# A change to a kernel

A Trainium2 kernel in Tile. Each change is traced through the code before it is run; then its result is given, and at the end why.

## The inputs

From the reference program:

~~~python
kernel_name = 'mk_macaron_d1_jaxref_r4_f99b67'
~~~

The reference program's inputs, by name, type and shape:

~~~text
L0_attn_x: float32 [4, 1024, 512]
L0_attn_Wq: float32 [512, 512]
L0_attn_bq: float32 [512]
L0_attn_Wk: float32 [128, 512]
L0_attn_bk: float32 [128]
L0_attn_Wv: float32 [128, 512]
L0_attn_bv: float32 [128]
L0_attn_Wo: float32 [512, 512]
L0_attn_bo: float32 [512]
L0_ffn_w_gate_up: float32 [4096, 512]
L0_ffn_w_proj: float32 [512, 2048]
~~~

## The kernel

This version passes the check below. Parts that the changes do not touch are left out, as marked.

~~~python
from contextlib import ExitStack
import numpy as np
import concourse.bass as bass
import concourse.tile as tile
from concourse import mybir
from concourse._compat import with_exitstack
from concourse.masks import make_identity
F32 = mybir.dt.float32
BF16 = mybir.dt.bfloat16
F32R = mybir.dt.float32r
AF = mybir.ActivationFunctionType
ALU = mybir.AluOpType
AX = mybir.AxisListType
PSUM = bass.MemoryType.PSUM
DRAM = bass.MemoryType.DRAM
P = 128
D = 512
H = 2048
HQ, HKV, HD = 32, 8, 16
G = HQ // HKV
SLOT = 32
W = 256
GROUP = 64
# ... lines 24 to 26 left out
DC = D // P
HC = H // P
@with_exitstack
def tile_macaron_block(
# ... lines 31 to 35 left out
    wk: bass.AP,
    bk: bass.AP,
    wv: bass.AP,
    bv: bass.AP,
    wo: bass.AP,
    bo: bass.AP,
    w_gate_up: bass.AP,
    w_proj: bass.AP,
    cos: bass.AP,
    sin: bass.AP,
    out: bass.AP,
):
    nc = tc.nc
    B, T, _ = x.shape
    NT = T // P
# ... lines 51 to 57 stand in the diff
    ident16 = const.tile([P, P], BF16, name="ident16")
    nc.vector.tensor_copy(ident16, ident)
    ones = const.tile([P, 1], F32, name="ones")
    nc.gpsimd.memset(ones, 1.0)
    mhalf = const.tile([P, 4], F32, name="mhalf")
    nc.gpsimd.memset(mhalf, -0.5)
    dram = ctx.enter_context(tc.tile_pool(name="dram", bufs=1, space=DRAM))
    d_w = dram.tile([5, P, DC, W], F32, name="d_w")
    ones_r = const.tile([P, P], F32R, name="ones_r")
    nc.vector.tensor_copy(ones_r, ones.to_broadcast([P, P]))
    d_guT = dram.tile([HC, 2, P, D], BF16, name="d_guT")
# ... lines 69 to 79 stand in the diff
        return streamed.tile([P, DC, P], BF16, tag="g16", name=name)
    def widen(t, name):
# ... lines 82 to 153 stand in the diff
        n = len(tiles)
        mv = small.tile([P, n, 2], F32, tag="mv", name=f"mv_{label}")
        for i, t in enumerate(tiles):
            st = small.tile([P, 6], F32, tag="st", name=f"st_{label}_{i}")
            nc.vector.bn_stats(st, t)
            nc.vector.bn_aggr(mv[:, i, :], st)
        var = small.tile([P, n], F32, tag="var", name=f"var_{label}")
        nc.vector.tensor_scalar(var, mv[:, :, 1], LN_EPS, None, ALU.add)
        rstd = small.tile([P, n], F32, tag="rstd", name=f"rstd_{label}")
        inverse_root(rstd, var, n)
        return mv, rstd
    def normal_rows(tiles, label, pool, tag, bufs=1, scales=None):
        mv, rstd = scales or normal_scales(tiles, label)
        for i, t in enumerate(tiles):
            xn = pool.tile([P, D], F32, tag=tag, name=f"xn_{label}_{i}", bufs=bufs)
            nc.vector.tensor_scalar(
                xn, t, mv[:, i, 0:1], rstd[:, i : i + 1], ALU.subtract, ALU.mult
            )
            yield xn
    def turned(xn, label, ps, tag, dst, low=None, bufs=None):
        pt = ps.tile([P, DC, P], F32, tag=tag, name=f"pxn_{label}", bufs=bufs)
        for c in range(DC):
            nc.tensor.transpose(pt[:, c, :], xn[:, c * P : (c + 1) * P], ident)
        nc.scalar.copy(dst, pt)
# ... lines 178 to 203 stand in the diff
            self.fetch(n + self.AHEAD, part)
        def tiles(self, k, some=range(4)):
            b, tb, _ = self.blocks[k]
            return [xt[b, tb * 4 + i] for i in some]
        def normalize(self, k, some, rows, ps, tag, bufs=1, scales=None, banks=None):
            if k not in self.inputs:
                pool = self.wp if k % 2 else self.even
                self.inputs[k] = [
                    pool.tile([P, DC, 512], F32R, tag=n, name=f"{n}_{self.label}_{k}", bufs=1)
                    for n in ("xT", "xL")
                ]
            xT, xL = self.inputs[k]
            label = f"{self.label}_{k}_{some[0]}"
            made = normal_rows(self.tiles(k, some), label, rows, "xn", bufs, scales)
            for i, xn in zip(some, made):
                cut = slice(i * P, (i + 1) * P)
                yield lambda xn=xn, i=i, cut=cut: turned(
                    xn, f"{label}_{i}", ps, tag, xT[:, :, cut], xL[:, :, cut], banks
                )
        def hidden(self, k, hc):
            wp, ps, label = self.wp, self.ps, f"{self.label}_{k}_{hc}"
            n = self.order.index((k, hc))
            gu = []
            for part in range(2):
                self.widen(n + 1, part)
                pg = ps.tile([P, 512], F32, tag="gu", name=f"gu_{label}_{part}")
# ... lines 230 to 238 left out
                gu.append(pg)
                if part == 0:
                    sg = wp.tile([P, 512], F32, tag="sg", name=f"sg_{label}", bufs=1)
                    nc.scalar.activation(sg, pg, AF.Silu)
            h = wp.tile([P, 512], F32, tag="h", name=f"h_{label}")
            nc.vector.tensor_tensor(h, sg, gu[1], ALU.mult)
            if hc == 0:
                acc = wp.tile([P, 512], F32, tag="acc", name=f"acc_{label}")
                nc.gpsimd.tensor_tensor(acc, h, h, ALU.mult)
                self.accs[k] = [acc]
            else:
                acc = self.accs[k][0]
                sq = wp.tile([P, 512], F32, tag="sq", name=f"sq_{label}", bufs=1)
                nc.gpsimd.tensor_tensor(sq, h, h, ALU.mult)
                if (k, hc) == self.order[-1]:
# ... lines 254 to 262 stand in the diff
        def project(self, k, hc, parts, some):
            if hc == 0 and 0 in some:
                self.pos[k] = [
                    self.ps.tile([P, D], F32, tag="po", name=f"po_{self.label}_{k}_{i}")
                    for i in range(4)
                ]
            for i in some:
                for n, h in enumerate(parts):
                    nc.tensor.matmul(
                        self.pos[k][i],
                        lhsT=h[:, i * P : (i + 1) * P],
                        rhs=w_pT[hc],
                        start=(hc == 0 and n == 0),
                        stop=(hc == HC - 1 and n == 1),
                    )
        def factors(self, k):
            label = f"{self.label}_{k}"
            pq = self.ps.tile([P, 4], F32, tag="gu", name=f"pq_{label}")
            for i in range(4):
                for n, acc in enumerate(self.accs[k]):
                    nc.tensor.matmul(
                        pq[:, i : i + 1],
                        lhsT=acc[:, i * P : (i + 1) * P],
                        rhs=ones,
                        start=(n == 0),
                        stop=(n == len(self.accs[k]) - 1),
                    )
            ms = small.tile([P, 4], F32, tag="ms", name=f"ms_{label}")
            nc.vector.tensor_scalar(ms, pq, 1.0 / H, RMS_EPS, ALU.mult, ALU.add)
            inv = small.tile([P, 4], F32, tag="inv", name=f"inv_{label}")
            inverse_root(inv, ms, 4)
            half = small.tile([P, 4], F32, tag="half", name=f"half_{label}")
            nc.vector.tensor_scalar(half, inv, 0.5, None, ALU.mult)
            return half
# ... lines 297 to 302 stand in the diff
                )
                if which == "z":
                    at = (tb * 4 + i) * P
                    nc.sync.dma_start(out[b, at : at + P, :], t)
                    if new is not None:
                        nb, ntb = new
                        self.later.append((2 + i, lambda i=i: load_x(nb, ntb * 4 + i)))
        def run(self):
            with tc.tile_pool(name=f"f{self.label}", bufs=2, reuse_waits="tile") as wp, tc.tile_pool(
# ... lines 312 to 330 stand in the diff
            due = []
# ... lines 332 to 344 stand in the diff
                    rest()
                if self.beside is not None:
                    self.beside(self.ps, (n - self.begin) / (last - 1 - self.begin))
                if behind is not None:
                    self.project(*behind, [2, 3])
                    if behind[1] == HC - 1:
                        self.end(behind[0], self.factors(behind[0]))
                if n < last:
                    rest()
                if k + 1 < len(self.blocks) and 4 <= hc < 12 and hc % 2 == 0:
                    for turn in self.normalize(k + 1, [hc // 2 - 2], self.wp, self.ps, "gu"):
                        self.later.append((hc + 1, turn))
                for step in [step for step in self.later if step[0] == hc]:
                    self.later.remove(step)
                    step[1]()
            for i in range(4):
                for behind in due:
                    self.project(*behind, [i])
                if i == 1:
                    half = self.factors(k)
# ... lines 365 to 370 stand in the diff
            self.issued, self.allowed, self.over, self.at = 0, 0, set(), {}
            self.pieces, self.slow = [], False
        def load(self, upto=None):
            if upto is not None:
                self.allowed = max(self.allowed, self.order.index(upto) + 1)
            while self.issued < self.allowed:
                n = self.issued
                if n >= 4 and self.order[n - 4] not in self.over:
                    return
                key = self.order[n]
                name = "_".join(map(str, key))
                tiles = [
                    self.pool.tile([P, T], F32R, tag=t, name=f"{t}_{name}") for t in ("p0", "p1", "p2")
                ]
                self.at[key] = tiles
                self.issued += 1
                self.pieces += LOADERS[key[0]](key, tiles)
                if not self.slow:
                    self.rest()
# ... lines 390 to 392 left out
        def rest(self):
            while self.pieces:
                self.piece()
# ... lines 396 to 399 left out
        _, b, g = key
        q, k = at[b].d_q, at[b].d_k
        sources = [q[g * G * HD : (g + 1) * G * HD].rearrange("m r t -> (m r) t")]
        for part in range(2):
# ... lines 404 to 409 left out
    def load_weights(n):
        def load(key, tiles):
            pieces = [
                lambda t=t, i=i: nc.sync.dma_start(
                    t.bitcast(F32), d_w[i].rearrange("p c k -> p (c k)")
                )
                for t, i in zip(tiles, range(*n))
            ]
            def tables():
                t = tiles[2].bitcast(F32)
                for src, at, m in ((bq, 0, D), (bk, D, KV), (bv, D + KV, KV)):
                    nc.sync.dma_start(t[:, at : at + m], src.partition_broadcast(P))
                for src, at in ((cos, D + 2 * KV), (sin, D + 2 * KV + NT * HD)):
                    nc.sync.dma_start(t[:, at : at + NT * HD], src.rearrange("p i d -> p (i d)"))
            return pieces + ([tables] if n[0] == 3 and key[1] < B else [])
# ... lines 425 to 433 left out
    def attention_input_output(new, old, then):
        n_in = B if new is None else new.b
        with tc.tile_pool(name=f"ai{n_in}", bufs=1, reuse_waits="tile") as wp, tc.tile_pool(
            name=f"aip{n_in}", bufs=1, space=PSUM, reuse_waits="tile"
# ... lines 438 to 451 left out
    def output(old, put, then, wp, ps):
        for i in range(6):
            put(i, range(DC - 1))
        while old.after:
            old.after.pop(0)()
        for i in range(4):
            put(i, range(DC - 1, DC))
        scales = normal_scales(then.tiles(0), "last")
        for i in range(4, 6):
            put(i, range(DC - 1, DC))
        put(6, range(DC))
        turns = list(then.normalize(0, range(4), wp, ps, "pt", 4, scales, 2))
        turns[0]()
        turns[1]()
        put(7, range(DC))
        turns[2]()
        turns[3]()
    def input_output(new, old, put, then, wp, ps):
        turn = None
# ... lines 471 to 478 stand in the diff
                new.rotate(n - 2)
            scales = new.scales(n + 1) if n + 1 < NT else None
            after = normal_scales(then.tiles(0, [n - 5]), f"f_{new.b}_{n}") if 5 <= n < 9 else None
            if n >= 2:
                new.rotated_sum(n - 2)
            if scales is not None:
                new.normalize(n + 1, wp, scales)
# ... lines 486 to 496 stand in the diff
                old.after.pop(0)()
        places.done(("in", new.b))
        places.load(("m", new.b, 0))
        if put is not None:
            for i in (6, 7):
                put(i, range(DC))
    class Attention:
        STEPS = NB * NT
        ITEMS = NT * 2
        TOTAL = HKV * ITEMS * G
        READY = (HKV - 1) * STEPS - 4
        FIRST = 3
        EARLY = (3 * ITEMS - 1) * G
        def __init__(self, b):
            self.b = b
            self.d_q = dram.tile([D, 2, T], F32, tag="d_q", name=f"d_q_{b}", bufs=2)
            self.d_k = dram.tile([2, KV, 2, T], F32, tag="d_k", name=f"d_k_{b}", bufs=2)
            self.d_o = dram.tile([HQ, 2, HD, T], F32, tag="d_o", name=f"d_o_{b}", bufs=2)
            self.aT, self.after, self.when = {}, [], 0
            self.counts, self.turns = [0] * G, [0] * HKV
            self.pm, self.mT, self.mrows = {}, {}, {}
            self.early_rows = None
            self.rows, self.xTs, self.made = {}, {}, {}
            self.turning = []
        def weights_in(self):
            aux = places.at["out", self.b][2].bitcast(F32)
            b_qkv = aux[:, : D + 2 * KV]
            tables = (
                aux[:, at : at + NT * HD].rearrange("p (i d) -> p i d", d=HD)
                for at in (D + 2 * KV, D + 2 * KV + NT * HD)
            )
            return (places.at["in", self.b], b_qkv, *tables)
        def scales(self, i):
            if i == 0 and self.early_rows is not None:
                return None
            return normal_scales([xt[self.b, i]], f"a_{self.b}_{i}")
        def normalize(self, i, wp, scales):
            if scales is None:
# ... lines 535 to 541 stand in the diff
            self.xTs[i] = wp.tile([P, DC, P], F32, tag="axT", name=f"axT_{label}", bufs=2)
            turned(self.rows.pop(i), label, ps, "pt", self.xTs[i])
        def project(self, i, ps):
            pq = ps.tile([P, D], F32, tag="pq", name=f"pq_{self.b}_{i}", bufs=2)
            pkv = ps.tile([P, 2 * KV], F32, tag="pkv", name=f"pkv_{self.b}_{i}")
            for pd, w in zip((pq[:, :W], pq[:, W:], pkv), self.weights_in()[0]):
                for c in range(DC):
                    nc.tensor.matmul(
                        pd,
                        lhsT=self.xTs[i][:, c, :],
                        rhs=w.bitcast(F32)[:, c * W : (c + 1) * W],
                        start=(c == 0),
                        stop=(c == DC - 1),
                    )
            self.made[i] = pq, pkv
# ... lines 557 to 582 left out
        def turn(self, i, wp, ps):
            b, qr = self.b, self.temporary(i)[3]
            at = slice(i * P, (i + 1) * P)
            pt = ps.tile([P, DC, P], F32, tag="pqT", name=f"pqT_{b}_{i}")
# ... lines 587 to 590 left out
            high = wp.tile([P, DC + 1, P], F32R, tag="high", name=f"qh_{b}_{i}")
            low = wp.tile([P, DC + 1, P], F32R, tag="low", name=f"ql_{b}_{i}")
# ... lines 593 to 643 left out
        def maxima(self, j, ps, bufs, passes):
            g, n = divmod(self.counts[j], self.ITEMS)
            self.counts[j] += 1
            i, half = divmod(n, 2)
# ... lines 648 to 663 left out
            def end():
                nc.vector.tensor_reduce(pm[:, i, j, half : half + 1], s, AX.X, ALU.max)
                self.turns[g] += 1
                if self.turns[g] == G * self.ITEMS:
                    self.subtract_maxima(g, ps, bufs)
                    places.done(("m", self.b, g))
            passes.append(step)
            return end
        def subtract_maxima(self, g, ps, bufs):
# ... lines 673 to 683 left out
            def turn():
                pt = ps.tile([P, 512], F32, tag=tag, name=f"pmT_{b}_{g}", bufs=bufs)
                nc.tensor.transpose(pt[:rows, :P], mst.rearrange("p j r i -> p (j r i)"), ident)
                mrow = small.tile([rows, P], F32R, tag="mrow", name=f"mrow_{b}_{g}", bufs=2)
                nc.vector.tensor_copy(mrow, pt[:rows, :P])
                self.mT[g] = dram.tile([rows, P], F32, tag="d_m", name=f"d_m_{b}_{g}", bufs=HKV)
                nc.gpsimd.dma_start(self.mT[g], mrow.bitcast(F32))
                if g == 0:
                    self.maxima_in(g, ring, 1)
# ... lines 693 to 716 left out
        def heads(self, keep):
            b = self.b
            with tc.tile_pool(name=f"ac{b}", bufs=2, reuse_waits="tile") as wp, tc.tile_pool(
                name=f"acp{b}", bufs=1, space=PSUM, reuse_waits="tile"
            ) as ps, tc.manual_schedule():
                self.run(keep, wp, ps)
        def run(self, keep, wp, ps):
            b = self.b
            o = None
            def scores(g, qh, kc, pair, passes):
# ... lines 727 to 742 left out
                def end():
                    nc.scalar.activation(w, s, AF.Exp, scale=1.0 / HD**0.5)
# ... lines 745 to 774 left out
            for n in range(HKV * self.STEPS):
# ... lines 776 to 786 left out
                turn = self.turning.pop(0) if self.turning else None
# ... lines 788 to 791 left out
                for pair, heads in zip((first, 1 - first), sides):
                    passes, beside = [], []
# ... lines 794 to 798 left out
                    together(passes, ends, beside, late=pair != first)
                if late is not None:
                    weigh(*late)
                if turn is not None:
                    turn()
                late = g, qh, kc, es
            weigh(*late)
            places.done(("s", b, HKV - 2))
            places.done(("s", b, HKV - 1))
    def together(passes, ends, beside=(), late=False):
        for part in range(3):
            for step in passes:
                step(part)
            for step in beside:
                if part >= late:
# ... lines 814 to 832 stand in the diff
        places.order += [(kind, b) for kind in ("in", "out", "t1", "t2")]
        places.order += [("m", b, 0), ("m", b, 1), ("m", b, 2), ("s", b, 0)]
        for g in range(Attention.FIRST, HKV):
            places.order += [("m", b, g), ("s", b, g - Attention.FIRST + 1)]
        places.order += [("s", b, g) for g in range(HKV - Attention.FIRST + 1, HKV)]
    places.order.append(("out", B))
    a, z = ([(b, tb, which) for b in range(B) for tb in range(NB)] for which in "az")
    a = a[NB:]
    blocks = []
    for b in range(B):
        n = 2 * NB - 1
        late = [t for t in z if t[0] < b][:n]
        need = [t for t in a if t[0] <= b + 1]
        late = late[: n - len(need)]
        early = a[: n - len(late)]
        a, z = a[len(early) :], z[len(late) :]
        blocks.append(late + early)
    blocks.append(z)
    def stage(b):
        return FeedForward(
            blocks[b],
            f"{b}",
            beside=at[b].early if b < B else None,
# ... lines 856 to 861 stand in the diff
        then.run()
        with tc.tile_pool(name=f"out{b}", bufs=1, side="right", reuse_waits="tile") as keep:
            at[b].heads(keep)
            then = stage(b + 1)
            attention_input_output(at[b + 1] if b + 1 < B else None, at[b], then)
    then.run()
def rope_tables(t):
    f = np.float32
    inv = f(1.0) / f(ROPE_BASE) ** (np.arange(0, HD, 2, dtype=f) / f(HD))
    ang = np.arange(t, dtype=f)[:, None] * inv[None, :].astype(f)
    c, s = np.cos(ang), np.sin(ang)
    tables = np.concatenate([c, c], 1), np.concatenate([-s, s], 1)
    return [
        np.ascontiguousarray(a.astype(f).reshape(t // P, P, HD).transpose(1, 0, 2)) for a in tables
# ... lines 876 to 889 left out
def kernel(**inputs):
# ... lines 891 to 896 left out
    args = [
        nc.dram_tensor(n, a.shape, mybir.dt.from_np(a.dtype), kind="ExternalInput").ap()
        for n, a in arrays.items()
    ]
    args.append(nc.dram_tensor("out_0_dram", shape, F32, kind="ExternalOutput").ap())
# ... lines 902 to 905 left out
~~~

## The check

Each version is built for the chip and then run in the instruction-level simulator with its race detector on. The run must end, and the outputs must be finite and agree with the reference within bounds. A version can fail by a data race, a semaphore race, a deadlock, NaN or inf, wrong values, a read of memory that it has not written, or a refusal by the build. The simulator fills memory that was never written with NaN and refuses most reads of bytes that still belong to an earlier tile. Tile gives a tile its slot at its first write; tiles of one tag take their slots in the order in which the code first writes them, while other ready work may be reordered; a deadlock over slots is found when the kernel is built.

## Change 1, to the kernel above

~~~diff
--- before.py
+++ after.py
@@ -51,7 +51,7 @@
     NB = T // 512
     KV = HKV * HD
     const = ctx.enter_context(tc.tile_pool(name="const", bufs=1))
-    xpool = ctx.enter_context(tc.tile_pool(name="xpool", bufs=(2 * NB + 1) * 4))
+    xpool = ctx.enter_context(tc.tile_pool(name="xpool", bufs=4))
     small = ctx.enter_context(tc.tile_pool(name="small", bufs=4))
     ident = const.tile([P, P], F32, name="ident")
     make_identity(nc, ident)
@@ -69,11 +69,10 @@
     w_pT = [const.tile([P, D], F32R, name=f"w_pT{c}") for c in range(HC)]
     streamed = ctx.enter_context(tc.tile_pool(name="streamed", bufs=6))
     widened = ctx.enter_context(tc.tile_pool(name="widened", bufs=3))
-    vs = const.tile([P, NT, HKV, SLOT], F32, name="vs")
-    nc.gpsimd.memset(vs[:, :, :, HD:], 1.0)
     xt = {}
+    slots = {(n // NB, n % NB): n for n in range(2 * NB + 1)}
     def load_x(b, i):
-        t = xpool.tile([P, D], F32, tag="x", name=f"x_{b}_{i}")
+        t = xpool.tile([P, D], F32, tag=f"x{slots[b, i // 4]}", name=f"x_{b}_{i}")
         nc.sync.dma_start(t, x[b, i * P : (i + 1) * P, :])
         xt[b, i] = t
     def narrow_tile(name):
@@ -82,72 +81,6 @@
         w = widened.tile([P, DC, P], F32R, tag="guT", name=name)
         nc.scalar.copy(w, t)
         return w
-    def ternary_weights(hc, wp, ps):
-        w = wp.tile([P, 12, P], F32, tag="w", name=f"w_{hc}")
-        r = slice(hc * P, (hc + 1) * P)
-        ru = slice(H + hc * P, H + (hc + 1) * P)
-        nc.sync.dma_start(w[:, 0:4, :], w_gate_up[r, :].rearrange("p (c k) -> p c k", k=P))
-        nc.sync.dma_start(w[:, 4:8, :], w_gate_up[ru, :].rearrange("p (c k) -> p c k", k=P))
-        nc.sync.dma_start(w[:, 8:12, :], w_proj[:, r].rearrange("(c p) k -> p c k", p=P))
-        n = 12 * P
-        ng = n // GROUP
-        def sixteen(name, bufs=1):
-            return wp.tile([P, n], BF16, tag=name, name=f"{name}_{hc}", bufs=bufs)
-        wb = sixteen("wb", 2)
-        nc.scalar.copy(wb, w.rearrange("p c k -> p (c k)"))
-        mean = small.tile([P, ng], F32, tag="wmean", name=f"wmean_{hc}")
-        nc.vector.tensor_reduce(
-            mean, wb.rearrange("p (a k) -> p a k", k=GROUP), AX.X, ALU.add, apply_absolute_value=True
-        )
-        scale = small.tile([P, ng], BF16, tag="wscale", name=f"wscale_{hc}")
-        nc.vector.tensor_scalar(scale, mean, 1.0 / GROUP, 1e-8, ALU.mult, ALU.max)
-        wide = sixteen("wide")
-        nc.scalar.copy(
-            wide.rearrange("p (a k) -> p a k", k=GROUP),
-            scale.unsqueeze(2).to_broadcast([P, ng, GROUP]),
-        )
-        bits = mybir.dt.uint16
-        double = sixteen("double")
-        nc.vector.tensor_scalar(double.bitcast(bits), wb.bitcast(bits), 0x7FFF, None, ALU.bitwise_and)
-        nc.vector.tensor_scalar(double, double, 2.0, None, ALU.mult)
-        mask = double
-        nc.vector.tensor_tensor(mask, double, wide, ALU.is_gt)
-        q = sixteen("wq", 2)
-        nc.vector.tensor_scalar(q.bitcast(bits), wb.bitcast(bits), 0x8000, None, ALU.bitwise_and)
-        nc.vector.tensor_tensor(q.bitcast(bits), q.bitcast(bits), wide.bitcast(bits), ALU.bitwise_or)
-        nc.vector.tensor_tensor(q, q, wb, ALU.subtract)
-        nc.vector.tensor_tensor(q, q, wb, ALU.add)
-        nc.vector.tensor_tensor(q, q, mask, ALU.mult)
-        w_guT = []
-        for part in range(3):
-            pt = ps.tile([P, DC, P], BF16, tag="gu", name=f"pw_{hc}_{part}")
-            for c in range(DC):
-                at = (part * DC + c) * P
-                nc.tensor.transpose(pt[:, c, :], q[:, at : at + P], ident16)
-            if part < 2:
-                w16 = wp.tile([P, DC, P], BF16, tag="w16", name=f"w16_{hc}_{part}", bufs=2)
-                nc.scalar.copy(w16, pt)
-                nc.sync.dma_start(d_guT[hc, part], w16.rearrange("p c k -> p (c k)"))
-                w_guT.append(widen(w16, f"guT_{hc}_{part}"))
-            else:
-                nc.scalar.copy(w_pT[hc].rearrange("p (c k) -> p c k", k=P), pt)
-        return w_guT
-    def attention_weights(n, wp, ps):
-        src, at, r = [
-            *[(wq, 0, r) for r in range(DC)],
-            (wk, D, 0),
-            (wv, D + KV, 0),
-            *[(wo, D + 2 * KV, r) for r in range(DC)],
-        ][n]
-        w = wp.tile([P, D], F32, tag="wa", name=f"wa_{n}")
-        nc.sync.dma_start(w, src[r * P : (r + 1) * P, :])
-        pt = ps.tile([P, DC, P], F32, tag="gu", name=f"pwa_{n}")
-        for c in range(DC):
-            nc.tensor.transpose(pt[:, c, :], w[:, c * P : (c + 1) * P], ident)
-        wT = wp.tile([P, DC, P], F32, tag="waT", name=f"waT_{n}")
-        nc.scalar.copy(wT, pt)
-        i, at = divmod(at + r * P, W)
-        nc.sync.dma_start(d_w[i, :, :, at : at + P], wT)
     def inverse_root(dst, src, n):
         nc.gpsimd.tensor_tensor(dst, src, mhalf[:, :n], ALU.pow)
     def normal_scales(tiles, label):
@@ -178,26 +111,22 @@
         if low is not None:
             nc.vector.tensor_tensor(low, pt, dst.bitcast(F32), ALU.subtract)
     class FeedForward:
-        AHEAD = 3
-        def __init__(self, blocks, label, prepare=None, beside=None, begin=1):
-            self.blocks, self.label, self.prepare, self.beside = blocks, label, prepare, beside
-            self.begin = begin
-            self.lag = 1 if prepare is not None else 2
+        AHEAD, LAG = 3, 2
+        def __init__(self, blocks, label, beside=None, begin=1):
+            self.blocks, self.label, self.beside, self.begin = blocks, label, beside, begin
             self.order = [(k, hc) for k in range(len(blocks)) for hc in range(HC)]
             self.inputs, self.pos, self.accs, self.weights = {}, {}, {}, {}
             self.narrow = {}
             self.later = []
             self.first = tc.tile_pool(name=f"x{label}", bufs=1, reuse_waits="tile")
             self.even = self.first.__enter__()
-        def fetched(self, n):
-            return n < len(self.order) and (self.prepare is None or self.order[n][0] > 0)
         def fetch(self, n, part):
-            if self.fetched(n):
+            if n < len(self.order):
                 k, hc = self.order[n]
                 t = self.narrow[n, part] = narrow_tile(f"g16_{self.label}_{k}_{hc}_{part}")
                 nc.sync.dma_start(t.rearrange("p c k -> p (c k)"), d_guT[hc, part])
         def widen(self, n, part):
-            if self.fetched(n):
+            if n < len(self.order):
                 k, hc = self.order[n]
                 w = widen(self.narrow.pop((n, part)), f"guT_{self.label}_{k}_{hc}_{part}")
                 self.weights.setdefault((k, hc), []).append(w)
@@ -254,9 +183,9 @@
                     self.accs[k].append(sq)
                 else:
                     nc.gpsimd.tensor_tensor(acc, acc, sq, ALU.add)
-            high = wp.tile([P, 512], F32R, tag="high", name=f"high_{label}", bufs=self.lag + 1)
+            high = wp.tile([P, 512], F32R, tag="high", name=f"high_{label}", bufs=self.LAG + 1)
             nc.scalar.copy(high, h)
-            low = wp.tile([P, 512], F32R, tag="low", name=f"low_{label}", bufs=self.lag + 1)
+            low = wp.tile([P, 512], F32R, tag="low", name=f"low_{label}", bufs=self.LAG + 1)
             return (high, low), lambda: nc.vector.tensor_tensor(
                 low, h, high.bitcast(F32), ALU.subtract
             )
@@ -297,6 +226,8 @@
         def end(self, k, half):
             b, tb, which = self.blocks[k]
             new = waiting.pop(0) if which == "z" and waiting else None
+            if new is not None:
+                slots[new] = slots[b, tb]
             for i, t in enumerate(self.tiles(k)):
                 nc.vector.scalar_tensor_tensor(
                     t, self.pos[k][i], half[:, i : i + 1], t, ALU.mult, ALU.add
@@ -312,19 +243,13 @@
                 name=f"fp{self.label}", bufs=4, space=PSUM, reuse_waits="tile"
             ) as ps:
                 self.wp, self.ps = wp, ps
-                if 0 not in self.inputs:
-                    for turn in self.normalize(0, [0, 1, 2, 3], wp, ps, "gu"):
-                        turn()
-                if self.prepare is not None:
+                with tc.manual_schedule():
+                    if self.beside is not None:
+                        places.slow = True
                     self.chunks()
-                else:
-                    with tc.manual_schedule():
-                        if self.beside is not None:
-                            places.slow = True
-                        self.chunks()
-                        if self.beside is not None:
-                            places.slow = False
-                            places.rest()
+                    if self.beside is not None:
+                        places.slow = False
+                        places.rest()
             self.first.__exit__(None, None, None)
         def chunks(self):
             last = len(self.order) - 1
@@ -332,13 +257,9 @@
             for n, (k, hc) in enumerate(self.order):
                 if self.beside is not None:
                     places.piece()
-                if self.prepare is not None:
-                    made = self.prepare(k, hc, self.ps)
-                    if made is not None:
-                        self.weights[k, hc] = made
                 parts, rest = self.hidden(k, hc)
                 due.append((k, hc, parts))
-                behind = due.pop(0) if len(due) > self.lag else None
+                behind = due.pop(0) if len(due) > self.LAG else None
                 if behind is not None:
                     self.project(*behind, [0, 1])
                 if n == last:
@@ -365,6 +286,285 @@
             self.end(k, half)
             for _, step in self.later:
                 step()
+    class First(FeedForward):
+        def groups(self):
+            self.kept = tc.tile_pool(name="kept", bufs=1)
+            self.banks = tc.tile_pool(name="fp0a", bufs=4, space=PSUM)
+            self.keep, self.ps = self.kept.__enter__(), self.banks.__enter__()
+            self.w, self.wb, self.wide, self.twice, self.q = {}, {}, {}, {}, {}
+            self.sg, self.made, self.units, self.parts = {}, {}, {}, {}
+            for n in range(4):
+                self.pos.setdefault(0, []).append(
+                    self.ps.tile([P, D], F32, tag="po", name=f"po_0a_0_{n}")
+                )
+            with tc.tile_pool(name="f0a", bufs=1) as wp, tc.tile_pool(name="wstage", bufs=1) as stage:
+                self.wp, self.stage = wp, stage
+                with tc.manual_schedule():
+                    self.begin_groups()
+                    for i in range(HC + 2):
+                        self.group(i)
+                    self.end(0, self.factors(0))
+        def projection(self):
+            with tc.manual_schedule():
+                for c in range(2):
+                    self.split(c)
+                    self.parts[1, c][1]()
+                for c in range(HC):
+                    if c + 2 < HC:
+                        self.split(c + 2)
+                    self.project(1, c, self.parts[1, c][0], [0, 1])
+                    self.project(1, c, self.parts[1, c][0], [2, 3])
+                    if c + 2 < HC:
+                        self.parts[1, c + 2][1]()
+                    if 6 <= c < 10:
+                        load_x(2, c - 6)
+                    if c == HC - 2:
+                        half = self.factors(1)
+                self.end(1, half)
+            self.banks.__exit__(None, None, None)
+            self.kept.__exit__(None, None, None)
+            self.first.__exit__(None, None, None)
+        ALL = ((0, 12),)
+        def load(self, hc):
+            if hc >= HC:
+                return
+            w = self.stage.tile([P, 12, P], F32, tag="w", name=f"w_{hc}")
+            r = slice(hc * P, (hc + 1) * P)
+            ru = slice(H + hc * P, H + (hc + 1) * P)
+            nc.sync.dma_start(w[:, 0:4, :], w_gate_up[r, :].rearrange("p (c k) -> p c k", k=P))
+            nc.sync.dma_start(w[:, 4:8, :], w_gate_up[ru, :].rearrange("p (c k) -> p c k", k=P))
+            nc.sync.dma_start(w[:, 8:12, :], w_proj[:, r].rearrange("(c p) k -> p c k", p=P))
+            self.w[hc] = w
+        def sixteen(self, name, hc, bufs=1):
+            return self.stage.tile([P, 12 * P], BF16, tag=name, name=f"{name}_{hc}", bufs=bufs)
+        def cast(self, hc, some=ALL):
+            if hc < HC:
+                if hc not in self.wb:
+                    self.wb[hc] = self.sixteen("wb", hc, 3)
+                for a, z in some:
+                    nc.scalar.copy(
+                        self.wb[hc][:, a * P : z * P],
+                        self.w[hc][:, a:z, :].rearrange("p c k -> p (c k)"),
+                    )
+        def double(self, hc, some=ALL):
+            if hc < HC:
+                if hc not in self.twice:
+                    self.twice[hc] = self.sixteen("twice", hc, 2)
+                for a, z in some:
+                    at = slice(a * P, z * P)
+                    nc.scalar.activation(self.twice[hc][:, at], self.wb[hc][:, at], AF.Abs, scale=2.0)
+        def scales(self, hc, some=ALL):
+            steps = []
+            for a, z in some if hc < HC else ():
+                ng = (z - a) * P // GROUP
+                at = slice(a * P, z * P)
+                by_group = self.wb[hc][:, at].rearrange("p (a k) -> p a k", k=GROUP)
+                mean = small.tile([P, ng], F32, tag="wmean", name=f"wmean_{hc}_{a}")
+                nc.vector.tensor_reduce(mean, by_group, AX.X, ALU.add, apply_absolute_value=True)
+                scale = small.tile([P, ng], BF16, tag="wscale", name=f"wscale_{hc}_{a}")
+                nc.vector.tensor_scalar(scale, mean, 1.0 / GROUP, 1e-8, ALU.mult, ALU.max)
+                def widen(scale=scale, at=at, ng=ng):
+                    if hc not in self.wide:
+                        self.wide[hc] = self.sixteen("wide", hc)
+                    nc.scalar.copy(
+                        self.wide[hc][:, at].rearrange("p (a k) -> p a k", k=GROUP),
+                        scale.unsqueeze(2).to_broadcast([P, ng, GROUP]),
+                    )
+                steps.append(widen)
+            return steps
+        def signs(self, hc, some=ALL):
+            bits = mybir.dt.uint16
+            for a, z in some if hc < HC else ():
+                if hc not in self.q:
+                    self.q[hc] = self.sixteen("wq", hc)
+                at = slice(a * P, z * P)
+                wide, mask, wb, q = (
+                    t[hc][:, at] for t in (self.wide, self.twice, self.wb, self.q)
+                )
+                nc.vector.tensor_tensor(mask, mask, wide, ALU.is_gt)
+                nc.vector.tensor_scalar(q.bitcast(bits), wb.bitcast(bits), 0x8000, None, ALU.bitwise_and)
+                nc.vector.tensor_tensor(
+                    q.bitcast(bits), q.bitcast(bits), wide.bitcast(bits), ALU.bitwise_or
+                )
+        def quantize(self, hc, some=ALL):
+            for a, z in some if hc < HC else ():
+                at = slice(a * P, z * P)
+                mask, wb, q = (t[hc][:, at] for t in (self.twice, self.wb, self.q))
+                nc.vector.tensor_tensor(q, q, wb, ALU.subtract)
+                nc.vector.tensor_tensor(q, q, wb, ALU.add)
+                nc.vector.tensor_tensor(q, q, mask, ALU.mult)
+        def transpose(self, hc, part):
+            pt = self.ps.tile([P, DC, P], BF16, tag="gu", name=f"pw_{hc}_{part}")
+            for c in range(DC):
+                at = (part * DC + c) * P
+                nc.tensor.transpose(pt[:, c, :], self.q[hc][:, at : at + P], ident16)
+            if part == 2:
+                nc.scalar.copy(w_pT[hc].rearrange("p (c k) -> p c k", k=P), pt)
+                return
+            name = f"guT_{hc}_{part}"
+            w = (widened.tile if part else self.stage.tile)(
+                [P, DC, P], F32R, tag="guT", name=name, bufs=3
+            )
+            nc.scalar.copy(w, pt)
+            w16 = narrow_tile(f"g16_{hc}_{part}")
+            nc.gpsimd.tensor_copy(w16, w.bitcast(F32))
+            nc.sync.dma_start(d_guT[hc, part], w16.rearrange("p c k -> p (c k)"))
+            for k in range(2):
+                self.weights.setdefault((k, hc), []).append(w)
+        def attention_weights(self, n):
+            src, at, r = [
+                *[(wq, 0, r) for r in range(DC)],
+                (wk, D, 0),
+                (wv, D + KV, 0),
+                *[(wo, D + 2 * KV, r) for r in range(DC)],
+            ][n]
+            w = self.wp.tile([P, D], F32, tag="xn", name=f"wa_{n}", bufs=4)
+            nc.sync.dma_start(w, src[r * P : (r + 1) * P, :])
+            def turn():
+                pt = self.ps.tile([P, DC, P], F32, tag="gu", name=f"pwa_{n}")
+                for c in range(DC):
+                    nc.tensor.transpose(pt[:, c, :], w[:, c * P : (c + 1) * P], ident)
+                wT = self.wp.tile([P, DC, P], F32, tag="xn", name=f"waT_{n}", bufs=4)
+                nc.scalar.copy(wT, pt)
+                i, col = divmod(at + r * P, W)
+                nc.sync.dma_start(d_w[i, :, :, col : col + P], wT)
+            return turn
+        def product(self, k, hc, part):
+            pg = self.ps.tile([P, 512], F32, tag="gu", name=f"gu_0a_{k}_{hc}_{part}")
+            for c in range(DC):
+                for low, xp in enumerate(self.inputs[k]):
+                    nc.tensor.matmul(
+                        pg,
+                        lhsT=self.weights[k, hc][part][:, c, :],
+                        rhs=xp[:, c, :],
+                        start=(c == 0 and low == 0),
+                        stop=(c == DC - 1 and low == 1),
+                    )
+            if part == 0:
+                sg = self.sg[k, hc] = self.wp.tile([P, 512], F32, tag="sg", name=f"sg_0a_{k}_{hc}")
+                nc.scalar.activation(sg, pg, AF.Silu)
+            else:
+                self.made[k, hc] = pg
+        def start(self, k, hc):
+            for part in range(2):
+                self.product(k, hc, part)
+        def finish(self, k, hc):
+            if (k, hc) not in self.made:
+                return
+            name = f"h_0a_{k}_{hc}"
+            if k == 0:
+                h = self.wp.tile([P, 512], F32, tag="h", name=name, bufs=2)
+            elif hc < 4:
+                h = xpool.tile([P, 512], F32, tag=f"x{2 * NB}", name=name)
+            else:
+                h = self.keep.tile([P, 512], F32, tag="h", name=name, bufs=HC - 4)
+            nc.vector.tensor_tensor(h, self.sg.pop((k, hc)), self.made.pop((k, hc)), ALU.mult)
+            self.units[k, hc] = h
+        def halves(self, k, hc, engine):
+            h = self.units[k, hc]
+            high, low = (
+                self.keep.tile([P, 512], F32R, tag=n, name=f"{n}_0a_{k}_{hc}", bufs=self.LAG + 1)
+                for n in ("high", "low")
+            )
+            nc.scalar.copy(high, h)
+            self.parts[k, hc] = (high, low), lambda: engine.tensor_tensor(
+                low, h, high.bitcast(F32), ALU.subtract
+            )
+        def tally(self, k, hc, square):
+            h = self.units.pop((k, hc))
+            if hc == 0:
+                acc = self.keep.tile([P, 512], F32, tag="acc", name=f"acc_0a_{k}", bufs=1)
+                self.accs[k] = [acc]
+                square(acc, h)
+            else:
+                acc = self.accs[k][0]
+                sq = self.keep.tile([P, 512], F32, tag="sq", name=f"sq_0a_{k}_{hc}")
+                square(sq, h)
+                nc.gpsimd.tensor_tensor(acc, acc, sq, ALU.add)
+        def split(self, hc):
+            self.halves(1, hc, nc.vector)
+            self.tally(1, hc, nc.scalar.square)
+        def begin_groups(self):
+            thirds = [((a, a + 4),) for a in (0, 4, 8)]
+            for i in range(4):
+                load_x(0, i)
+            self.load(0)
+            for i in range(4, NT):
+                load_x(0, i)
+            for third in thirds:
+                self.cast(0, third)
+            self.load(1)
+            self.double(0, thirds[0])
+            scales = normal_scales(self.tiles(0), "0a_0")
+            for widen in self.scales(0, thirds[0]):
+                widen()
+            turns = list(self.normalize(0, range(4), self.wp, self.ps, "gu", 4, scales))
+            self.signs(0, thirds[0])
+            self.quantize(0, thirds[0])
+            for turn in turns:
+                turn()
+            steps = self.scales(0, thirds[1])
+            self.double(0, thirds[1])
+            steps[0]()
+            self.transpose(0, 0)
+            self.product(0, 0, 0)
+            self.signs(0, thirds[1])
+            self.quantize(0, thirds[1])
+            steps = self.scales(0, thirds[2])
+            self.double(0, thirds[2])
+            steps[0]()
+            self.transpose(0, 1)
+            self.cast(1)
+            self.load(2)
+            self.double(1)
+            self.product(0, 0, 1)
+            self.signs(0, thirds[2])
+            self.quantize(0, thirds[2])
+            self.transpose(0, 2)
+            self.cast(2)
+            self.load(3)
+            for widen in self.scales(1):
+                widen()
+        def group(self, i):
+            self.finish(0, i - 1)
+            if 2 <= i:
+                for some in ([0, 1], [2, 3]):
+                    self.project(0, i - 2, self.parts[0, i - 2][0], some)
+            if 1 <= i <= HC:
+                self.halves(0, i - 1, nc.gpsimd)
+                self.parts[0, i - 1][1]()
+                self.tally(0, i - 1, lambda dst, h: nc.gpsimd.tensor_tensor(dst, h, h, ALU.mult))
+            if 1 <= i < HC:
+                for part in range(3):
+                    self.transpose(i, part)
+            steps = self.scales(i + 2)
+            if i < 2:
+                if i > 0:
+                    self.start(0, i)
+                some = [2 * i, 2 * i + 1]
+                scales = normal_scales(self.tiles(1, some), f"0a_1_{i}")
+                self.signs(i + 1)
+                for turn in self.normalize(1, some, self.wp, self.ps, "gu", 4, scales):
+                    turn()
+            else:
+                self.start(1, i - 2)
+                self.signs(i + 1)
+            if 5 <= i < 15:
+                turn = self.attention_weights(i - 5)
+            self.cast(i + 3)
+            self.load(i + 4)
+            self.double(i + 2)
+            for widen in steps:
+                widen()
+            if i >= 2:
+                self.finish(1, i - 2)
+            if 2 <= i < HC:
+                self.start(0, i)
+            self.quantize(i + 1)
+            if 5 <= i < 15:
+                turn()
+            if 2 <= i < 2 + NT:
+                load_x(1, i - 2)
     class Places:
         def __init__(self, pool):
             self.pool, self.order = pool, []
@@ -471,8 +671,6 @@
         for n in range(NT + 2):
             if n == 0:
                 new.normalize(0, wp, new.scales(0))
-            if n < NT:
-                new.turn_in(n, wp, ps)
             if 1 <= n <= NT:
                 new.project(n - 1, ps)
             if n >= 2:
@@ -486,11 +684,13 @@
             behind, turn = turn, None
             if after is not None:
                 (turn,) = then.normalize(0, [n - 5], wp, ps, "pt", 2, after)
+            if behind is not None:
+                behind()
             if put is not None:
                 for i in {3: (0, 1), 4: (2,), 5: (3,), 8: (4,), 9: (5,)}.get(n, ()):
                     put(i, range(DC))
-            if behind is not None:
-                behind()
+            if n < NT:
+                new.turn_in(n, wp, ps)
             if n >= 2:
                 new.turn(n - 2, wp, ps)
             if put is not None and 1 <= n < 3:
@@ -535,7 +735,7 @@
                 self.rows[i] = self.early_rows
             else:
                 (self.rows[i],) = normal_rows(
-                    [xt[self.b, i]], f"a_{self.b}_{i}", wp, "xa", 1, scales
+                    [xt[self.b, i]], f"a_{self.b}_{i}", wp, "xa", 2, scales
                 )
         def turn_in(self, i, wp, ps):
             label = f"a_{self.b}_{i}"
@@ -814,19 +1014,12 @@
                     step(part - late)
         for end in ends:
             end()
-    waiting = [(b, tb) for b in range(B) for tb in range(NB)]
-    for _ in range(2 * NB + 1):
-        b, tb = waiting.pop(0)
-        for i in range(4):
-            load_x(b, tb * 4 + i)
-    with tc.tile_pool(name="wstage", bufs=2) as stage:
-        def prepare(k, hc, ps):
-            if k == 0:
-                return ternary_weights(hc, stage, ps)
-            if 2 <= hc < 12:
-                attention_weights(hc - 2, stage, ps)
-        FeedForward([(0, tb, "a") for tb in range(NB)], "0a", prepare=prepare).run()
+    waiting = [(b, tb) for b in range(B) for tb in range(NB)][2 * NB + 1 :]
+    first = First([(0, tb, "a") for tb in range(NB)], "0a")
+    first.groups()
     ring = ctx.enter_context(tc.tile_pool(name="ring", bufs=4, side="right"))
+    vs = ring.tile([P, NT, HKV, SLOT], F32, tag="vs", name="vs", bufs=1)
+    nc.gpsimd.memset(vs[:, :, :, HD:], 1.0)
     places = Places(ring)
     at = [Attention(b) for b in range(B)]
     for b in range(B):
@@ -856,6 +1049,7 @@
             begin=1 if b > 0 else 4,
         )
     places.load(("t2", 0))
+    first.projection()
     then = stage(0)
     attention_input_output(at[0], None, then)
     for b in range(B):
~~~

### Trace

1. The hunks in order.
 - xpool goes to bufs=4 with one tag per block, `x{slots[...]}`.
 - `vs` leaves const; the two weight helpers leave.
 - FeedForward loses `prepare` and `lag`; `end` sets `slots[new]`; `run` and `chunks` lose the first-block branches.
 - New class `First`: pools x0a, kept, fp0a (PSUM tags po and gu), f0a, wstage; writes `w_pT`, `d_guT`, `d_w`.
 - `input_output` moves `turn_in` and `behind()`; tag xa goes to bufs 2.
 - The start-up loads go; `vs` enters ring; `first.groups()` and `first.projection()` are called.

2. x slots. `load_x(2, c - 6)` and five entries fit NB=2, T=1024, NT=8. `slots` is (0,0):0, (0,1):1, (1,0):2, (1,1):3, (2,0):4. `begin_groups` loads batch 0, `load_x(1, i - 2)` at i=2..9 loads batch 1, and c=6..9 loads (2,0). All five blocks get bytes. Does x4 clash with `h` for hc<4, tagged `x{2 * NB}`? Those four are last read by `split(3)` and its low subtraction, both issued by c=1; the loads come at c=6. Later, `slots[new] = slots[b, tb]` precedes the deferred `load_x`, and each block has four tiles per tag. Closed.

3. Stage buffers, per trip of `group(i)`.
 - `w`, one slot: `cast(i+3)` then `load(i+4)`; begin ends at load(3), group 0 casts 3 and loads 4.
 - `wb`, three: `cast(i+3)` takes the slot of wb[i], whose last reader `quantize(i)` ran in group i-1. Live: i+1, i+2, i+3.
 - `twice`, two: `double(i+2)` takes the slot of i, also finished in group i-1.
 - `wide`, one: `signs(i+1)` is issued before the widen steps of i+2.
 - `wq`, one: transposes of q[i] open group i, `signs(i+1)` follows; q[0] is transposed in begin.
 At i=15 `signs(16)` and `cast(18)` are guarded by `hc < HC`; nothing is touched. In begin, each third has cast, double and widen before its signs.

4. Weights tag guT, three slots in stage and three in widened. Tiles of hc are made in group hc, used by `start(0,hc)` there and by `start(1,hc)` in group hc+2. Group 3 takes the slot of hc=0, last read in group 2. At i=17, `start(1,15)` still finds its tile. `w_pT[i-2]` is written at least two groups before `project(0, i-2)`.

5. sg has one slot. Order: finish(0,i-1), start(1,i-2), finish(1,i-2), start(0,i). Each finish pops sg before the next Silu writes it. In group 0, sg[0,0] stays live and nothing else takes the slot; group 1 opens with finish(0,0). Acceptable.

6. PSUM: po 4 + gu 4 = 8 banks. Does gu circle? Held across other work is only the part-1 bank awaiting `finish`. Made[0,0] is held over transpose(0,2) and two turns of group 0, with three more banks rotating, and each of those is evacuated by code issued before its successor. No later instruction is needed to release an earlier one. `groups` makes four po tiles, and `project` at hc==0 replaces `self.pos[0]` with four more of the same name. Does that need eight banks? A slot is given at first write; the first four are never written, so they take none. The repeated name is not something the printed lines treat as an error. pos[1] is first written after `end(0, ...)` has read pos[0].

7. Kept tiles. high and low have three slots: in projection split(c+2) makes c, c+1, c+2 live; project(c-1) was issued earlier. acc has one: acc of k=0 is read by `factors(0)` before split(0) writes k=1. `factors(1)` at c=14 follows split(15) at c=13. Accumulators are complete. The 12 kept `h` slots cover hc 4..15.

8. Space in groups, bytes per partition: const 34112 from the printed tiles (w_pT 32768, ident 512, ident16 256, ones and mhalf 64, ones_r 512). xpool 40960. streamed 6144, widened 6144. x0a 16384. kept 24576+6144+6144+2048+2048=40960. f0a 16384+8192+2048+4096=30720. wstage 6144+9216+6144+3072+3072+6144=33792. Sum 209216. The Trainium skill gives about 208 KiB, leaving about 3,600 for small. Its printed tags at four slots: mv, st, var, rstd, ms, inv, half 128 each, 896; wmean 384; wscale 256; later mrow 1024: 2560. About 1 KiB is left; lines left out could add tags to small. It fits by the printed lines, narrowly. During projection f0a and wstage are gone (64512), while ring brings 49152+8192, and 1024+4096 for tags pm and mT; less than before.

9. Operands. GpSimd work (`tensor_copy(w16, w...)`, squares, low subtraction) is all SBUF, as the Trainium skill's PSUM rule requires. `finish` on Vector takes one PSUM input and one SBUF input. `AF.Abs` with scale 2.0 gives |2w|, exact in bf16, matching the removed mask and multiply. `nc.scalar.square` is a new call; a Square activation exists, and the printed lines do not show the method.

10. DRAM. `d_guT[hc, part]` is written from w16, an exact bf16 copy of ternary weights. `d_w` gets its ten pieces at i=5..14, turns included, before `places.load(("t2", 0))`. These are Tile tiles, so readers are ordered.

11. Queue order. On sync, `load(i+4)` waits on `cast(i+3)`, which waits on quantize(i) of an earlier group. Tag xn, four slots: wa_n then waT_n, each read in its own group. No cycle appears.

12. `input_output`. At n, rows[n+1] is made while rows[n] is unturned: two xa slots serve exactly that. `project(n-1)` uses axT from trip n-1; `turn_in(n)` takes the slot of n-2, read by project in trip n-1. At n=9 no turn_in runs and no projection is due. `behind()` still runs before the next normalisation overwrites it.

13. Removed start-up normalisation in `run`: does stage(0) still get inputs? `then.normalize(0, [n - 5], ...)` runs for n=5..8, with turns at n=6..9. All four columns are written. For `vs`, the ones memset follows ring creation and precedes every attention read; pool lifetime lasts to the end. Pools close banks, kept, x0a, in LIFO order.

14. Forecast: no ordering or slot fault was found. The riskiest new access is `h` in tag x4 against `load_x(2, ...)`, closed by `if 6 <= c < 10` after `split(3)`. Remaining doubt is the narrow space in step 8 and the builder's view of `nc.scalar.square` and the repeated po names. A pass is expected.

Verdict before the run: it passes the check (chance of passing: 73 in 100).

### Result

The version passed the check. It also gave the right result on a Trainium2 chip.

## Why change 1 passed

A near version deadlocked:

~~~text
DeadlockException: Deadlock detected!
Tile pxn_a_0_6_2795 (needed by I-2796, InstMatmult from kernel.py::109) is waiting for a slot of tag 'pt' of pool 'aip0' (bufs=1); all of that tag's slots are held by pxn_0_0_0_0_2787.
Tile xn_a_0_7_0_2783 (needed by I-2784, InstTensorScalarPtr from kernel.py::102) is waiting for a slot of tag 'xa' of pool 'ai0' (bufs=1); all of that tag's slots are held by xn_a_0_6_0_2714.
If the tiles on a line above must be live at the same time, raise bufs= for their tag or give some of them another tag.
  line 1096, in kernel: with tile.TileContext(nc) as tc:
~~~

From that version to this one:

~~~diff
--- before.py
+++ after.py
@@ -736,5 +736,5 @@
             else:
                 (self.rows[i],) = normal_rows(
-                    [xt[self.b, i]], f"a_{self.b}_{i}", wp, "xa", 1, scales
+                    [xt[self.b, i]], f"a_{self.b}_{i}", wp, "xa", 2, scales
                 )
         def turn_in(self, i, wp, ps):
~~~

The place that could most easily break is the moved `new.turn_in(n, wp, ps)`. Within a trip, `new.normalize(n + 1, wp, scales)` now writes row n+1 before `turn_in(n)` reads row n, so two `xa` tiles are live at once. The line that keeps this right is the `xa` call with bufs 2.

With bufs 1 the build stopped at n=6. The message says `xn_a_0_7_0_2783` waits for the `xa` slot held by `xn_a_0_6_0_2714`. That row is released only when `turn_in(6)` transposes it into `pxn_a_0_6_2795`, which waits for the single `pt` slot held by `pxn_0_0_0_0_2787`. That bank belongs to the turn made at n=5 and run by `behind()` at n=6.

In `turned`, its last reader is `nc.vector.tensor_tensor(low, pt, dst.bitcast(F32), ALU.subtract)`, written after the `xa` write on the same engine. Most likely the waiting `xa` write blocks that subtraction and closes the cycle; the message does not name this link. In earlier trips no such turn holds `pt`.

The rule comes from the message: tiles of a tag that must be live together need that many bufs. Before the change, `turn_in(n)` stood ahead of that normalisation, so one slot was enough.

The trace in hindsight. Step 12 decided it: "two xa slots serve exactly that" is the line whose lack deadlocked, though the cycle through `pt` was not followed there and step 14 ranked `h` in the x tag as riskier.

Step 12 also errs with "`behind()` still runs before the next normalisation". `(turn,) = then.normalize(0, [n - 5], wp, ps, "pt", 2, after)` is consumed before `behind()`; the second xn slot protects the pending row.

Step 2's T=1024 rests on the printed shape of `L0_attn_x`. Step 8's sum recounts to 209216, leaving about 3,600. The pass settles its doubt over unseen `small` tags, and those of steps 6 and 14 over the repeated po names and `nc.scalar.square`. Step 4's "Tiles of hc are made in group hc" does not hold for hc=0, whose tiles `begin_groups` makes and first uses in `self.product(0, 0, 0)` and `self.product(0, 0, 1)`; its slot count is unaffected.

To carry over. When a consumer is moved below the producer of the next tile of its tag, count the tiles of that tag then live, and check whether another single-slot tag and an engine's order complete a cycle.
